# Reordered cross-attention group pipeline (next-group prefetch, evacuation order, residual store and load) and deeper buffering of the expert output gather

A Trainium2 kernel in raw Bass, reviewed for correctness before it was run.

## The reference

~~~python
import numpy as np
import jax
import jax.numpy as jnp
def _softmax(x, axis=-1):
    return jax.nn.softmax(x, axis=axis)
def _gelu(x):
    return jax.nn.gelu(x, approximate=True)
def _silu(x):
    return jax.nn.silu(x)
def _sigmoid(x):
    return jax.nn.sigmoid(x)
def _layernorm(x, axis=-1, eps=1e-05):
    m = jnp.mean(x, axis=axis, keepdims=True)
    v = jnp.var(x, axis=axis, keepdims=True)
    return (x - m) / jnp.sqrt(v + eps)
def _scatter_add(tgt, idx, src, axis=0):
    return tgt.at[idx].add(src)
def _segment_sum(src, seg, n):
    return jax.ops.segment_sum(src, seg, n)
kernel_name = 'mk_perceiver_d1_seqx_r4_4d3fb5'
def setup_inputs(seed: int=0):
    np.random.seed(seed)
    _w = jnp.asarray
    def _rec_inputs():
        import jax
        import jax.numpy as jnp
        _rk = jax.random.key(seed)
        x = 7.22e-05 + 1 * jax.random.normal(jax.random.fold_in(_rk, 1), (128, 32, 256), jnp.float32)
        _lenS = 32 - jax.random.randint(jax.random.fold_in(_rk, 7), (128,), 0, max(1, 32 // 4) + 1, jnp.int32)
        _lenS2 = 257 - jax.random.randint(jax.random.fold_in(_rk, 8), (128,), 0, max(1, 257 // 4) + 1, jnp.int32)
        _ctx_1024P = jax.random.normal(jax.random.fold_in(_rk, 11), (128, 16, 256), jnp.float32)
        _ctx_1024c = jax.random.dirichlet(jax.random.fold_in(_rk, 511), 0.3 * jnp.ones((16,), jnp.float32), (128, 257))
        _ctx_1024t = jnp.einsum('bsk,bkd->bsd', _ctx_1024c, _ctx_1024P)
        _ctx_1024t = _ctx_1024t * jax.lax.rsqrt(jnp.mean(jnp.square(_ctx_1024t)) + 1e-12) * 0.953939
        ctx_1024 = 4.13588e-05 + 0.999923 * (_ctx_1024t + 0.3 * jax.random.normal(jax.random.fold_in(_rk, 611), (128, 257, 256), jnp.float32))
        return (x, ctx_1024)
    x, ctx_1024 = _rec_inputs()
    def _L0_xattn_setup():
        import jax, jax.numpy as jnp
        import numpy as np
        H, D_MODEL, D_K, D_V = (16, 256, 64, 64)
        B, S = (4, 512)
        def _xavier(key, shape):
            fan_in, fan_out = (shape[-2], shape[-1])
            limit = jnp.sqrt(6.0 / (fan_in + fan_out))
            return jax.random.uniform(key, shape, jnp.float32, -limit, limit)
        key = jax.random.key(seed)
        kq, kk, kv, kwq, kwk, kwv, kwo = jax.random.split(key, 7)
        return {'Q': jax.random.normal(kq, (B, S, D_MODEL), jnp.float32), 'K': jax.random.normal(kk, (B, S, D_MODEL), jnp.float32), 'V': jax.random.normal(kv, (B, S, D_MODEL), jnp.float32), 'W_Q': _xavier(kwq, (H, D_MODEL, D_K)), 'W_K': _xavier(kwk, (H, D_MODEL, D_K)), 'W_V': _xavier(kwv, (H, D_MODEL, D_V)), 'W_O': _xavier(kwo, (H * D_V, D_MODEL))}
    _L0_xattn_all = _L0_xattn_setup()
    _L0_xattn_in = {k: v for k, v in _L0_xattn_all.items() if k in ('W_Q', 'W_K', 'W_V', 'W_O')}
    del _L0_xattn_all
    def _L0_attn_setup():
        import jax, jax.numpy as jnp
        import numpy as np
        NUM_HEADS = 16
        D_MODEL = 256
        HEAD_DIM = D_MODEL // NUM_HEADS
        NEG_INF = -1000000000.0
        def alibi_bidirectional_bias(num_heads, seq_len, dtype=jnp.float32):
            half = num_heads // 2
            base = 24.0 ** (1.0 / half)
            slopes = (1.0 / base ** jnp.arange(1, half + 1, dtype=dtype))[:, None, None]
            pos = jnp.arange(seq_len)
            rel = (pos[None, :] - pos[:, None]).astype(dtype)
            neg = jnp.full((seq_len, seq_len), NEG_INF, dtype=dtype)
            fwd = slopes * jnp.tril(rel) + jnp.triu(neg, 1)
            bwd = slopes * jnp.triu(-rel) + jnp.tril(neg, -1)
            return jnp.concatenate([fwd, bwd], axis=0)
        key = jax.random.key(seed)
        ks = jax.random.split(key, 9)
        B, S, D = (2, 512, D_MODEL)
        sc = 1.0 / np.sqrt(D)
        inp = {'x': jax.random.normal(ks[0], (B, S, D), dtype=jnp.float32)}
        inp['Wq'] = jax.random.normal(ks[1], (D, D), dtype=jnp.float32) * sc
        inp['bq'] = jnp.zeros((D,), dtype=jnp.float32)
        inp['Wk'] = jax.random.normal(ks[2], (D, D), dtype=jnp.float32) * sc
        inp['bk'] = jnp.zeros((D,), dtype=jnp.float32)
        inp['Wv'] = jax.random.normal(ks[3], (D, D), dtype=jnp.float32) * sc
        inp['bv'] = jnp.zeros((D,), dtype=jnp.float32)
        inp['Wf'] = jax.random.normal(ks[4], (D, D), dtype=jnp.float32) * sc
        inp['bf'] = jnp.zeros((D,), dtype=jnp.float32)
        return inp
    _L0_attn_all = _L0_attn_setup()
    _L0_attn_in = {k: v for k, v in _L0_attn_all.items() if k in ('Wq', 'bq', 'Wk', 'bk', 'Wv', 'bv', 'Wf', 'bf')}
    del _L0_attn_all
    def _L0_ffn_setup():
        import math
        import jax, jax.numpy as jnp
        import numpy as np
        CAPACITY_FACTOR = 1.25
        key = jax.random.key(seed)
        ks = jax.random.split(key, 5)
        B, S, H, F, E = (4, 1024, 256, 256, 32)
        scale_in = 1.0 / math.sqrt(H)
        scale_mid = 1.0 / math.sqrt(F)
        return {'x': jax.random.normal(ks[0], (B, S, H), dtype=jnp.float32), 'w_router': jax.random.normal(ks[1], (H, E), dtype=jnp.float32) * scale_in, 'w_gate': jax.random.normal(ks[2], (E, H, F), dtype=jnp.float32) * scale_in, 'w_up': jax.random.normal(ks[3], (E, H, F), dtype=jnp.float32) * scale_in, 'w_down': jax.random.normal(ks[4], (E, F, H), dtype=jnp.float32) * scale_mid}
    _L0_ffn_all = _L0_ffn_setup()
    _L0_ffn_in = {k: v for k, v in _L0_ffn_all.items() if k in ('w_router', 'w_gate', 'w_up', 'w_down')}
    del _L0_ffn_all
    return {'x': x, 'ctx_1024': ctx_1024, 'L0_xattn_W_Q': _L0_xattn_in['W_Q'], 'L0_xattn_W_K': _L0_xattn_in['W_K'], 'L0_xattn_W_V': _L0_xattn_in['W_V'], 'L0_xattn_W_O': _L0_xattn_in['W_O'], 'L0_attn_Wq': _L0_attn_in['Wq'], 'L0_attn_bq': _L0_attn_in['bq'], 'L0_attn_Wk': _L0_attn_in['Wk'], 'L0_attn_bk': _L0_attn_in['bk'], 'L0_attn_Wv': _L0_attn_in['Wv'], 'L0_attn_bv': _L0_attn_in['bv'], 'L0_attn_Wf': _L0_attn_in['Wf'], 'L0_attn_bf': _L0_attn_in['bf'], 'L0_ffn_w_router': _L0_ffn_in['w_router'], 'L0_ffn_w_gate': _L0_ffn_in['w_gate'], 'L0_ffn_w_up': _L0_ffn_in['w_up'], 'L0_ffn_w_down': _L0_ffn_in['w_down']}
def reference(x, ctx_1024, L0_xattn_W_Q, L0_xattn_W_K, L0_xattn_W_V, L0_xattn_W_O, L0_attn_Wq, L0_attn_bq, L0_attn_Wk, L0_attn_bk, L0_attn_Wv, L0_attn_bv, L0_attn_Wf, L0_attn_bf, L0_ffn_w_router, L0_ffn_w_gate, L0_ffn_w_up, L0_ffn_w_down):
    import jax
    import jax.numpy as jnp
    def _L0_xattn_ref(Q, K, V, W_Q, W_K, W_V, W_O):
        import jax, jax.numpy as jnp
        import numpy as np
        H, D_MODEL, D_K, D_V = (16, 256, 64, 64)
        B, S = (4, 512)
        def _xavier(key, shape):
            fan_in, fan_out = (shape[-2], shape[-1])
            limit = jnp.sqrt(6.0 / (fan_in + fan_out))
            return jax.random.uniform(key, shape, jnp.float32, -limit, limit)
        q = jnp.einsum('bsm,hmk->bhsk', Q, W_Q)
        k = jnp.einsum('bsm,hmk->bhsk', K, W_K)
        v = jnp.einsum('bsm,hmv->bhsv', V, W_V)
        scale = 1.0 / jnp.sqrt(jnp.asarray(q.shape[-1], q.dtype))
        scores = jnp.einsum('bhqk,bhsk->bhqs', q, k) * scale
        attn = jax.nn.softmax(scores, axis=-1)
        heads = jnp.einsum('bhqs,bhsv->bhqv', attn, v)
        concat = jnp.transpose(heads, (0, 2, 1, 3)).reshape(Q.shape[0], Q.shape[1], -1)
        return concat @ W_O
    def _L0_attn_ref(x, Wq, bq, Wk, bk, Wv, bv, Wf, bf):
        import jax, jax.numpy as jnp
        import numpy as np
        NUM_HEADS = 16
        D_MODEL = 256
        HEAD_DIM = D_MODEL // NUM_HEADS
        NEG_INF = -1000000000.0
        def alibi_bidirectional_bias(num_heads, seq_len, dtype=jnp.float32):
            half = num_heads // 2
            base = 24.0 ** (1.0 / half)
            slopes = (1.0 / base ** jnp.arange(1, half + 1, dtype=dtype))[:, None, None]
            pos = jnp.arange(seq_len)
            rel = (pos[None, :] - pos[:, None]).astype(dtype)
            neg = jnp.full((seq_len, seq_len), NEG_INF, dtype=dtype)
            fwd = slopes * jnp.tril(rel) + jnp.triu(neg, 1)
            bwd = slopes * jnp.triu(-rel) + jnp.tril(neg, -1)
            return jnp.concatenate([fwd, bwd], axis=0)
        B, S, D = x.shape
        H, hd = (NUM_HEADS, HEAD_DIM)
        def heads(y):
            return y.reshape(B, S, H, hd).transpose(0, 2, 1, 3)
        q = heads(x @ Wq + bq)
        k = heads(x @ Wk + bk)
        v = heads(x @ Wv + bv)
        bias = alibi_bidirectional_bias(H, S, x.dtype)
        scores = jnp.einsum('bhqd,bhkd->bhqk', q, k) * (1.0 / np.sqrt(hd)) + bias[None]
        attn = jax.nn.softmax(scores, axis=-1)
        out = jnp.einsum('bhqk,bhkd->bhqd', attn, v)
        out = out.transpose(0, 2, 1, 3).reshape(B, S, D)
        return out @ Wf + bf
    def _L0_ffn_ref(x, w_router, w_gate, w_up, w_down):
        import math
        import jax, jax.numpy as jnp
        import numpy as np
        CAPACITY_FACTOR = 1.25
        B, S, H = x.shape
        E = w_gate.shape[0]
        T = B * S
        C = int(math.ceil(CAPACITY_FACTOR * T / E))
        xt = x.reshape(T, H)
        logits = xt @ w_router
        probs = jax.nn.softmax(logits, axis=-1)
        top1 = jnp.argmax(probs, axis=-1)
        gate = jnp.take_along_axis(probs, top1[:, None], axis=1)[:, 0]
        onehot = jax.nn.one_hot(top1, E, dtype=jnp.int32)
        pos = jnp.cumsum(onehot, axis=0)[jnp.arange(T), top1] - 1
        accepted = pos < C
        slot = jnp.where(accepted, top1 * C + pos, E * C)
        buf = jnp.zeros((E * C + 1, H), dtype=x.dtype).at[slot].set(xt)
        buf = buf[:E * C].reshape(E, C, H)
        g = jnp.einsum('ech,ehf->ecf', buf, w_gate)
        u = jnp.einsum('ech,ehf->ecf', buf, w_up)
        y = jnp.einsum('ecf,efh->ech', jax.nn.silu(g) * u, w_down)
        out_tok = y.reshape(E * C, H)[jnp.clip(slot, 0, E * C - 1)]
        out_tok = jnp.where(accepted[:, None], out_tok * gate[:, None], 0.0)
        return (xt + out_tok).reshape(B, S, H)
    x = x + _L0_xattn_ref(_layernorm(x, axis=-1), ctx_1024, ctx_1024, L0_xattn_W_Q, L0_xattn_W_K, L0_xattn_W_V, L0_xattn_W_O)
    x = x + _L0_attn_ref(_layernorm(x, axis=-1), L0_attn_Wq, L0_attn_bq, L0_attn_Wk, L0_attn_bk, L0_attn_Wv, L0_attn_bv, L0_attn_Wf, L0_attn_bf)
    x = x + _L0_ffn_ref(_layernorm(x, axis=-1), L0_ffn_w_router, L0_ffn_w_gate, L0_ffn_w_up, L0_ffn_w_down)
    return x
_drawn_inputs = setup_inputs
def setup_inputs(seed=0):
    import zlib
    import numpy as np
    out = dict(_drawn_inputs(seed))
    spreads = {'L0_attn_bq': (0.0, 0.564),
     'L0_attn_bk': (0.0, 0.8),
     'L0_attn_bv': (0.0, 0.1),
     'L0_attn_bf': (0.0, 0.1)}
    factors = {}
    for name, (base, spread) in spreads.items():
        noise = np.random.default_rng([zlib.crc32(name.encode()), seed]).standard_normal(out[name].shape)
        drawn = base * np.exp(spread * noise) if base else spread * noise
        out[name] = jnp.asarray(drawn.astype(out[name].dtype))
    for name, factor in factors.items():
        out[name] = (out[name] * factor).astype(out[name].dtype)
    return out
~~~

## The kernel before

This version passed the check below.

Parts that the change does not touch are left out, as marked.

~~~python
from contextlib import ExitStack
import numpy as np
import concourse.bass as bass
from concourse import mybir
F32 = mybir.dt.float32
F32R = mybir.dt.float32r
I32 = mybir.dt.int32
U32 = mybir.dt.uint32
ALU = mybir.AluOpType
ACT = mybir.ActivationFunctionType
AX = mybir.AxisListType
P = 128
NB, SQ, D = 128, 32, 256
KC = D // P
T = NB * SQ
LK = 257
LM = LK - 1
H, DK = 16, 64
NP = H // 2
GB = 8
GT = GB * SQ
G = NB // GB
RT = H * SQ // P
HR = P // SQ
NX = 3 * RT
ZR = 8
EPS = 1e-5
PASSES = ((0, 0), (0, 1), (1, 0))
def fp(ap):
    return ap.bitcast(F32)
def prepare(nc, ins, wq, wkt, wv, wo, cxt, xnt, half, ident, scratch):
    with ExitStack() as ctx:
        def sb(name, shape, dt=F32):
            return ctx.enter_context(nc.sbuf_tensor(name, shape, dt))
        def sem(name):
            return ctx.enter_context(nc.semaphore(name))
# ... lines 37 to 43 left out
        turn = [ctx.enter_context(nc.psum_tensor(f"turn{i}", [P, 512], F32)) for i in range(4)]
# ... lines 45 to 76 left out
        def _(act):
# ... lines 78 to 88 left out
            act.wait_ge(x_turned, 1)
            nc.scalar.activation(xnt[:, 0], x_ps[:, :], ACT.Copy).then_inc(xnt_hi, 1)
            act.wait_ge(w_in[2], 16)
            nc.scalar.activation(wv[:, 0, :], stage[:, 2, :], ACT.Copy).then_inc(w_hi, 1)
# ... lines 93 to 144 left out
def cross_attention(nc, ins, wq, wkt, wv, wo, cxt, xnt, half, ident, scratch):
    with ExitStack() as ctx:
        def sb(name, shape, dt=F32):
            return ctx.enter_context(nc.sbuf_tensor(name, shape, dt))
        def sem(name):
            return ctx.enter_context(nc.semaphore(name))
        def psum(name):
            return [ctx.enter_context(nc.psum_tensor(f"{name}{i}", [P, 512], F32)) for i in range(2)]
# ... lines 153 to 166 left out
        px = sb("px", [P, NX])
        pt = sb("pt", [P, 2, KC, 512], F32R)
        xp = sb("xp", [NX, RT, P], F32R)
        cxg = sb("cxg", [NX, GB, D], F32R)
# ... lines 171 to 173 left out
        s_bank, pt_bank, u_bank, m_bank = psum("s_bank"), psum("pt_bank"), psum("u_bank"), psum("m_bank")
        order = {"s": [], "pt": [], "u": [], "m": []}
        ahead = [("ct", 0), ("q", 0), ("q", 1), ("d", 0), ("d", 1)]
        LB = 5
        early = {7: 0, 11: 1, 13: 2}
        order["m"] += [("q", p) for p in range(2, NP)]
        for h in range(2, H):
            order["su"[h // 2 % 2]].append(("d", h))
            if h in early:
                order["s"].append(("s", 0, early[h]))
        for b in range(GB):
            order["s"] += [("s", b, r) for r in range(RT) if (b, r) not in [(0, r) for r in early.values()]]
            order["pt"] += [("pt", b, c) for c in range(KC)]
            order["u"] += [("u", b, d) for d in range(KC)]
            order["m"] += [("px", b - 1)] * (b >= 1) + [("ct", b + 1)] * (b + 1 < GB) + [("xt", 0), ("xt", 1)] * (b == LB)
        order["m"] += [("px", GB - 1)] + ahead[0:3] + [("out", 0), ("out", 1)]
        for p in range(NP):
            order[("s", "pt")[p % 2]].append(("e", p))
        order["s"] += ahead[3:5]
        assert all(len(o) % 2 == 0 for o in order.values())
        banks = {"s": s_bank, "pt": pt_bank, "u": u_bank, "m": m_bank}
        ring = {what: (name, n) for name, o in order.items() for n, what in enumerate(o)}
        def bank_of(what):
# ... lines 197 to 206 left out
        empties = {name: sem(f"{name}_emptied") for name in order}
        first_fills = {"s": len(order["s"]) - 2, "pt": len(order["pt"]), "u": len(order["u"]), "m": len(order["m"]) - 5}
        def filled(g, what, back=0):
            name, n = ring[what]
# ... lines 211 to 221 left out
        mask_in, cx_in, x_in, x_out, xn_in = sem("mask_in"), sem("g_cx_in"), sem("g_x_in"), sem("g_x_out"), sem("xn_in")
        aggregated, moments, rstd_done, xn_done, xt_hi = sem("aggregated1"), sem("moments1"), sem("rstd_done1"), sem("xn_done1"), sem("xt_hi")
        c_in = [sem(f"c_in{i}") for i in range(2)]
        pad_set, passed, passed_sp = sem("pad_set"), sem("passed1"), sem("passed_sp")
        s_max, p_scaled, p_inv = sem("s_max"), sem("p_scaled"), sem("p_inv")
        ct_hi, q_hi, d_hi, pt_hi, u_hi, e_hi = (sem(f"{n}_hi") for n in ("ct", "q", "d", "pt", "u", "e"))
        c_hi, c_split, ct_last = sem("c_hi"), sem("c_split"), sem("ct_last")
        px_hi, px_done = sem("px_hi"), sem("px_done")
# ... lines 230 to 236 left out
        def _(sp):
            def store_x1(g):
                sp.wait_ge(*emptied(g, ("out", 1)))
                sp.sem_inc(passed_sp, 1)
                sp.dma_start(x1_rows[bass.ds(g, 1)].rearrange("g p c d -> p (g c) d"), xg[:, :, :]).then_inc(x_out, 16)
            def group(g, first=False, last=False):
                for b in range(GB):
                    sp.wait_ge(c_split, (g + 1) * GB + b - 1)
                    sp.sem_inc(passed_sp, 1)
                    if not (first and b < 2):
                        sp.wait_ge(*filled(g, ("ct", two_ago(b)[0]), two_ago(b)[1]))
                        sp.sem_inc(passed_sp, 1)
                    sp.dma_start(craw[:, b % 2, :, :].rearrange("p c d -> p (c d)"),
                                 ctx_rows[bass.ds(g * GB + b, 1), 0:LM * D].rearrange("b (p n) -> (b p) n", p=P)
                                 ).then_inc(c_in[b % 2], 16)
                    if b == 1:
                        if not first:
                            sp.wait_ge(*filled(g, ("xt", 1), 1))
                            sp.sem_inc(passed_sp, 1)
                        sp.dma_start(xn[:, :, :], x_rows[bass.ds(g if last else g + 1, 1)].rearrange("g p c d -> p (g c) d")).then_inc(xn_in, 16)
                        if not first:
                            sp.wait_ge(*filled(g, ("u", GB - 1, KC - 1), 1))
                        for t, part in enumerate((0, 0, 1)):
                            sp.dma_start(fp(cxg[t * RT:(t + 1) * RT, :, :]),
                                         scratch["cx"][part, bass.ds(g * GB, GB), :].partition_broadcast(RT)
                                         ).then_inc(cx_in, 16)
                        if not first:
                            store_x1(g - 1)
                            sp.wait_ge(x_out, g * 16)
                        sp.dma_start(xg[:, :, :], x_rows[bass.ds(g, 1)].rearrange("g p c d -> p (g c) d")).then_inc(x_in, 16)
            sp.dma_start(mask[:, :], ins["mask"]).then_inc(mask_in, 16)
            group(0, first=True)
            with sp.Fori(1, G - 1) as g:
                group(g)
            group(G - 1, last=True)
            store_x1(G - 1)
            sp.wait_ge(x_out, G * 16)
        @block.gpsimd
        def _(pool):
            pool.memset(fp(ct[:, :, :, :, LM + 1:LM + 2]), 0.0).then_inc(pad_set, 1)
            pool.sem_inc(c_split, GB)
            with pool.Fori(0, G) as g:
                def split_c(b):
# ... lines 280 to 282 left out
                def last_row(b):
                    pool.wait_ge(*filled(g, ("s", two_ago(b)[0], RT - 1), two_ago(b)[1]))
                    pool.sem_inc(passed, 1)
                    pool.tensor_copy(ct[:, b % 2, :, :, LM], fp(cxt[:, :, :, bass.ds(g * GB + b, 1)]).rearrange("p a c b -> p a (c b)")).then_inc(ct_last, 1)
                def scale(b):
# ... lines 288 to 290 left out
                def last_prob(b):
                    pool.wait_ge(p_scaled, g * GB + b + 1)
                    pool.wait_ge(*filled(g, ("px", (b - 1) % GB), int(b == 0)))
                    pool.sem_inc(passed, 1)
                    pool.tensor_copy(pxh[:, :], prob[:, b % 2, :, LM]).then_inc(px_hi, 1)
                    pool.wait_ge(px_hi, g * GB + b + 1)
                    pool.sem_inc(passed, 1)
                    pool.tensor_copy(px[:, 0:RT], fp(pxh[:, :]))
                    pool.tensor_copy(px[:, 2 * RT:3 * RT], fp(pxh[:, :]))
# ... lines 300 to 306 left out
                for b in range(GB):
# ... lines 308 to 312 left out
                    if b + 1 < GB:
                        split_c(b + 1)
                    if b == LB - 2:
                        rstd_next()
        @block.scalar
        def _(act):
            act.sem_inc(empties["m"], first_fills["m"] + 2)
            def high(g, out, what, done):
                act.wait_ge(*filled(g, what))
                nc.scalar.activation(out, held(what, out), ACT.Copy).then_inc(done, 1)
            def q_high(g, p):
                high(g, qt[:, p % 2, 0, :], ("q", p), q_hi)
            def d_high(g, h):
                high(g, qu[:, 0, :, :, h, :], ("d", h), d_hi)
            def ct_high(g, b):
                high(g, ct[:, b % 2, 0, :, 0:LM], ("ct", b), ct_hi)
            def group(g, last=False):
                def c_high(b):
# ... lines 331 to 333 left out
                    nc.scalar.activation(cs[:, s, 0, :, :], craw[:, s, :, :], ACT.Copy).then_inc(c_hi, 1)
                def exps(b, r):
                    act.wait_ge(s_max, g * GB * RT + RT * b + r + 1)
                    act.wait_ge(*filled(g, ("px", two_ago(b)[0]), two_ago(b)[1]))
                    nc.scalar.activation(prob[:, b % 2, r, :], bank_of(("s", b, r))[:, 0:LK], ACT.Exp, bias=negmax[:, b % 2, r:r + 1],
                                         accum_out=rowsum[:, b % 2, r:r + 1]).then_inc(empties["s"], 1)
                c_high(0)
                for p in range(2, NP):
                    q_high(g, p)
                    if 2 * p - 3 in early:
                        exps(0, early[2 * p - 3])
                    d_high(g, 2 * p - 2)
                    d_high(g, 2 * p - 1)
                ct_high(g, 1)
                exps(0, early[H - 3])
                d_high(g, H - 2)
                d_high(g, H - 1)
                for b in range(GB + 1):
                    if 0 < b < GB:
                        exps(b, 0)
                        c_high(b)
                        exps(b, 1)
                    if b == LB + 1:
                        for c in range(KC):
                            high(g, xnt[:, 0, c, :], ("xt", c), xt_hi)
                    if b:
                        high(g, pt[:, 0, 0, :], ("pt", b - 1, 0), pt_hi)
                        high(g, pt[:, 0, 1, :], ("pt", b - 1, 1), pt_hi)
                    if 0 < b < GB:
                        exps(b, 2)
                    if b < GB:
                        exps(b, 3)
                    if 0 < b < GB - 1:
                        ct_high(g, b + 1)
                    if b:
                        for d in range(KC):
                            high(g, qu[:, 0, d, b - 1, :, :].rearrange("p h q -> p (h q)"), ("u", b - 1, d), u_hi)
                if not last:
                    ct_high(g + 1, 0)
                    q_high(g + 1, 0)
                for p in range(NP):
                    act.wait_ge(*filled(g, ("e", p)))
                    for s in range(2):
                        r = slice(s * DK, (s + 1) * DK)
                        op = nc.scalar.activation(heads[r, 0, p, :], bank_of(("e", p))[r, s * GT:(s + 1) * GT], ACT.Copy)
                    op.then_inc(e_hi, 1)
                if not last:
                    q_high(g + 1, 1)
                    d_high(g + 1, 0)
                    d_high(g + 1, 1)
            ct_high(0, 0)
            q_high(0, 0)
            q_high(0, 1)
            d_high(0, 0)
            d_high(0, 1)
            with act.Fori(0, G - 1) as g:
                group(g)
            group(G - 1, last=True)
        @block.vector
        def _(dve):
            for name in ("s", "pt", "u"):
                dve.sem_inc(empties[name], first_fills[name] + 2)
            dve.wait_ge(mask_in, 16)
            def low(out, hi, what, hi_sem, hi_count):
                dve.wait_ge(hi_sem, hi_count)
                dve.tensor_tensor(out, held(what, out), fp(hi), ALU.subtract).then_inc(empties_of(what), 1)
            def ct_low(g, b):
                low(ct[:, b % 2, 1, :, 0:LM], ct[:, b % 2, 0, :, 0:LM], ("ct", b), ct_hi, g * GB + b + 1)
            def q_low(g, p):
                low(qt[:, p % 2, 1, :], qt[:, p % 2, 0, :], ("q", p), q_hi, g * NP + p + 1)
            def d_low(g, h):
                low(qu[:, 1, :, :, h, :], qu[:, 0, :, :, h, :], ("d", h), d_hi, g * H + h + 1)
            def group(g, last=False):
                def maxs(b, r):
                    dve.wait_ge(*filled(g, ("s", b, r)))
                    dve.tensor_reduce(negmax[:, b % 2, r:r + 1], bank_of(("s", b, r))[:, 0:LK], AX.X, ALU.max, negate=True).then_inc(s_max, 1)
# ... lines 410 to 412 left out
                def p_low(b, c):
                    low(pt[:, 1, c, :], pt[:, 0, c, :], ("pt", b, c), pt_hi, (g * GB + b) * KC + c + 1)
                def u_low(b, d):
                    hi, lo = (qu[:, i, d, b, :, :].rearrange("p h q -> p (h q)") for i in range(2))
                    low(lo, hi, ("u", b, d), u_hi, (g * GB + b) * KC + d + 1)
                def spread_px(b):
                    dve.wait_ge(*filled(g, ("px", b)))
                    dve.tensor_tensor(xp[:, :, :], bank_of(("px", b))[0:NX, 0:P].unsqueeze(1).broadcast_to([NX, RT, P]),
                                      mask[:, :].unsqueeze(2).broadcast_to([NX, RT, P]), ALU.mult).then_inc(empties["m"], 1)
                for p in range(2, NP):
                    if 2 * p - 3 in early:
                        maxs(0, early[2 * p - 3])
                    q_low(g, p)
                    d_low(g, 2 * p - 2)
                    d_low(g, 2 * p - 1)
                ct_low(g, 1)
                maxs(0, early[H - 3])
                d_low(g, H - 2)
                d_low(g, H - 1)
                for b in range(GB + 1):
                    if 0 < b < GB:
                        maxs(b, 0)
                        maxs(b, 1)
                    if b > 1:
                        u_low(b - 2, 1)
                    if b == LB + 1:
                        for c in range(KC):
                            low(xnt[:, 1, c, :], xnt[:, 0, c, :], ("xt", c), xt_hi, g * KC + c + 1)
                    if 0 < b < GB:
                        maxs(b, 2)
                    if b:
                        p_low(b - 1, 0)
                        spread_px(b - 1)
                    if b < GB:
                        maxs(b, 3)
                    if b:
                        p_low(b - 1, 1)
                    if b < GB:
                        invert(b)
                    if b == 0:
                        dve.wait_ge(p_inv, g * GB + 1)
                        for r in range(RT):
                            op = dve.tensor_scalar(prob[:, 0, r, :], prob[:, 0, r, :], rinv[:, 0, r:r + 1], None, ALU.mult)
                        op.then_inc(p_scaled, 1)
                    if 0 < b < GB - 1:
                        ct_low(g, b + 1)
                    if b == LB - 2:
                        dve.wait_ge(xn_in, (g + 1) * 16)
                        for c in range(KC):
                            dve.bn_stats(stats[:, c, :], xn[:, c, :])
                        dve.drain()
                        for c in range(KC):
                            op = dve.bn_aggr(mean_var[:, c, :], stats[:, c, :])
                        op.then_inc(aggregated, 1)
                        dve.wait_ge(aggregated, g + 1)
                        dve.tensor_scalar(mean_var[:, :, 1], mean_var[:, :, 1], EPS, None, ALU.add).then_inc(moments, 1)
                    if b == LB - 1:
                        dve.wait_ge(rstd_done, g + 1)
                        for c in range(KC):
                            op = dve.tensor_scalar(xn[:, c, :], xn[:, c, :], mean_var[:, c, 0:1], rstd[:, c, :], ALU.subtract, ALU.mult)
                        op.then_inc(xn_done, 1)
                    if b:
                        u_low(b - 1, 0)
                u_low(GB - 1, 1)
                if not last:
                    ct_low(g + 1, 0)
                    q_low(g + 1, 0)
                for p in range(NP):
                    dve.wait_ge(e_hi, g * NP + p + 1)
                    for s in range(2):
                        r = slice(s * DK, (s + 1) * DK)
                        op = dve.tensor_tensor(heads[r, 1, p, :], bank_of(("e", p))[r, s * GT:(s + 1) * GT],
                                               fp(heads[r, 0, p, :]), ALU.subtract)
                    op.then_inc(empties_of(("e", p)), 1)
                if not last:
                    q_low(g + 1, 1)
                    d_low(g + 1, 0)
                    d_low(g + 1, 1)
                dve.wait_ge(x_in, (g + 1) * 16)
                for t in range(KC):
                    dve.wait_ge(*filled(g, ("out", t)))
                    dve.tensor_tensor(xg[:, t, :], bank_of(("out", t))[:, 0:D], xg[:, t, :], ALU.add).then_inc(empties["m"], 1)
            ct_low(0, 0)
            q_low(0, 0)
            q_low(0, 1)
            d_low(0, 0)
            d_low(0, 1)
            with dve.Fori(0, G - 1) as g:
                group(g)
            group(G - 1, last=True)
        @block.tensor
        def _(pe):
            pe.wait_ge(pad_set, 1)
            for name in order:
                pe.sem_inc(fills[name], first_fills[name])
            def product(out, terms, first=True, last=True):
                for i, (w, m) in enumerate(terms):
                    mm = pe.matmul(out, w, m, start=first and i == 0, stop=last and i == len(terms) - 1)
                return mm
            def turn_c(g, b):
                out = bank_of(("ct", b))
                pe.wait_ge(c_in[b % 2], (g * (GB // 2) + b // 2 + 1) * 16)
# ... lines 515 to 519 left out
                mm.then_inc(fills["m"], 1)
            def project_q(g, p):
                pe.wait_ge(*bank_free(g, ("q", p)))
                product(bank_of(("q", p))[:, 0:GT],
                        [(wq[:, i, c * H * DK + p * P:c * H * DK + (p + 1) * P], xnt[:, j, c, :])
                         for i, j in PASSES for c in range(KC)]).then_inc(fills["m"], 1)
            def q_to_context(g, p):
# ... lines 527 to 534 left out
            def group(g, last=False):
# ... lines 536 to 546 left out
                def turn_p(b, c):
                    out = bank_of(("pt", b, c))
                    pe.wait_ge(p_scaled, g * GB + b + 1)
                    pe.wait_ge(*bank_free(g, ("pt", b, c)))
                    for r in range(RT):
                        mm = pe.transpose(out[:, r * P:(r + 1) * P], prob[:, b % 2, r, c * P:(c + 1) * P], ident[:, :])
                    mm.then_inc(fills["pt"], 1)
                def turn_px(b):
                    pe.wait_ge(px_done, g * GB + b + 1)
                    pe.wait_ge(*bank_free(g, ("px", b)))
                    pe.transpose(bank_of(("px", b))[0:NX, 0:P], px[:, :], ident[:, :]).then_inc(fills["m"], 1)
                def attend(b):
                    outs = [bank_of(("u", b, d))[:, :] for d in range(KC)]
                    for c in range(KC):
                        pe.wait_ge(pt_hi, (g * GB + b) * KC + c + 1)
                        for d, out in enumerate(outs):
                            if c == 0 and d == 0:
                                pe.wait_ge(c_split, (g + 1) * GB + b + 1)
                                if b == 0:
                                    pe.wait_ge(cx_in, (g + 1) * 48)
                            if c == 0:
                                pe.wait_ge(*bank_free(g, ("u", b, d)))
                            product(out, [(cs[:, b % 2, i, c, d * P:(d + 1) * P], pt[:, 0, c, :]) for i in range(2)], first=(c == 0), last=False)
                    pe.wait_ge(*emptied(g, ("px", b)))
                    pe.wait_ge(*emptied(g, ("pt", b, KC - 1)))
                    for d, out in enumerate(outs):
                        dd = slice(d * P, (d + 1) * P)
                        product(out, [(cxg[:, b, dd], xp[:, :, :].rearrange("t r n -> t (r n)"))]
                                + [(cs[:, b % 2, 0, c, dd], pt[:, 1, c, :]) for c in range(KC)], first=False).then_inc(fills["u"], 1)
                for p in range(1, NP):
                    if p + 1 < NP:
                        project_q(g, p + 1)
                    q_to_context(g, p)
                    if p == NP - 2:
                        turn_c(g, 1)
                    if 2 * p + 1 in early:
                        scores(0, early[2 * p + 1])
                for b in range(GB + 1):
                    if 0 < b < GB:
# ... lines 586 to 589 left out
                        turn_p(b - 1, 1)
                    if 0 < b < GB:
                        scores(b, 2)
                    if b:
                        turn_px(b - 1)
                    if b < GB:
                        scores(b, 3)
                    if 0 < b < GB - 1:
                        turn_c(g, b + 1)
                    if b:
                        attend(b - 1)
                    if b == LB:
                        pe.wait_ge(xn_done, g + 1)
                        for c in range(KC):
                            pe.wait_ge(*bank_free(g, ("xt", c)))
                            for t in range(KC):
                                mm = pe.transpose(bank_of(("xt", c))[:, t * P:(t + 1) * P], xn[:, t, c * P:(c + 1) * P], ident[:, :])
                            mm.then_inc(fills["m"], 1)
                if not last:
                    turn_c(g + 1, 0)
                    pe.wait_ge(*emptied(g, ("xt", 1)))
                    project_q(g + 1, 0)
                else:
                    pe.sem_inc(fills["m"], 3)
                    pe.sem_inc(empties["m"], 3)
                for p in range(NP):
                    if p == 0:
                        pe.wait_ge(*emptied(g, ("u", GB - 1, KC - 1)))
                    pe.wait_ge(*bank_free(g, ("e", p)))
                    product(bank_of(("e", p))[:, :],
                            [(wv[:, i, c * H * DK + p * P:c * H * DK + (p + 1) * P],
                              qu[:, j, c, :, 2 * p:2 * p + 2, :].rearrange("p b h q -> p h b q"))
                             for i, j in PASSES for c in range(KC)]).then_inc(fills_of(("e", p)), 1)
                if not last:
                    project_q(g + 1, 1)
                    q_to_context(g + 1, 0)
                pe.wait_ge(*emptied(g, ("e", NP - 2)))
                pe.wait_ge(*emptied(g, ("e", NP - 1)))
                for t in range(KC):
                    pe.wait_ge(*bank_free(g, ("out", t)))
                    product(bank_of(("out", t))[:, 0:D],
                            [(heads[:, i, p, t * P:(t + 1) * P], wo[:, j, p * D:(p + 1) * D])
                             for i, j in PASSES for p in range(NP)]).then_inc(fills["m"], 1)
            turn_c(0, 0)
            project_q(0, 0)
            project_q(0, 1)
            q_to_context(0, 0)
            pe.wait_ge(*emptied(0, ("q", 1)))
            pe.sem_inc(fills["m"], 2)
            pe.sem_inc(empties["m"], 2)
            with pe.Fori(0, G - 1) as g:
                group(g)
            group(G - 1, last=True)
EXPERTS, CAP = 32, 160
HS, HD = 16, D // 16
HC = P // HD
SKIP = float(4 * EXPERTS * CAP)
def self_attention(nc, ins, scratch, gate, slot, z, ident):
    with ExitStack() as ctx:
        def sb(name, shape, dt=F32):
            return ctx.enter_context(nc.sbuf_tensor(name, shape, dt))
        def sem(name):
            return ctx.enter_context(nc.semaphore(name))
# ... lines 653 to 676 left out
        rstd2 = sb("rstd2", [P, KC, 1])
        xt = sb("xt", [P, KC, GT])
        xt2 = sb("xt2", [P, KC, GT])
        q_t = sb("q_t", [P, KC, GT])
# ... lines 681 to 705 left out
        bank = [ctx.enter_context(nc.psum_tensor(f"bank{i}", [P, 512], F32)) for i in range(8)]
# ... lines 707 to 733 left out
        HA = 5
        N_W = 7 + 6
# ... lines 736 to 830 left out
        def _(act):
            def copy_xt(i):
                act.wait_ge(xt_full, 1 + i + 1)
                act.wait_ge(v_full, 1 + i)
                nc.scalar.activation(xt[:, :, :].rearrange("p c t -> p (c t)"), xt_b[:, :], ACT.Copy).then_inc(xt_ok, 1)
            def bias_q(i):
                act.wait_ge(q_full, i + 1)
# ... lines 838 to 1202 left out
def experts(nc, ins, scratch, gate, slot, z, ident, out):
    with ExitStack() as ctx:
        def sb(name, shape, dt=F32):
            return ctx.enter_context(nc.sbuf_tensor(name, shape, dt))
        def sem(name):
            return ctx.enter_context(nc.semaphore(name))
        NS = 4
        JR = 2
        PR = CAP // JR
        w = [sb(f"w_expert{n}", [P, NS, KC, D]) for n in range(3)]
        rows = sb("rows", [PR, NS, JR, D])
        bt = sb("bt", [P, NS, KC, CAP])
        ex = sb("ex", [P, NS, KC, CAP])
        act_t = sb("act_t", [P, NS, KC, CAP])
        y = sb("y", [PR, NS, JR, D])
        NG = 2
        TG = 4
        yt = sb("y_rows", [P, NG, TG, D])
        idx = sb("idx", [P, NG, TG], I32)
        gcol = sb("gcol", [P, NG, TG])
        idx_ok, gc_ok, passed = sem("idx_ok"), sem("gc_ok"), sem("passed3")
        bank = [ctx.enter_context(nc.psum_tensor(f"ebank{i}", [P, 512], F32)) for i in range(8)]
        bt_b, g_b, u_b, y_b = bank[0:2], bank[2:4], bank[4:6], bank[6:8]
        w_in = [sem(f"we_in{s}") for s in range(NS)]
        r_in = [sem(f"rows_in{s}") for s in range(NS)]
        y_out = [sem(f"y_out{s}") for s in range(NS)]
        y_in = [sem(f"yr_in{s}") for s in range(NG)]
        o_out = sem("o_out")
        bt_full, bt_ok, gu_full, ex_ok, plus, inv, gate_ok, act_ok, y_full, y_ok, o_ok = (
            sem(n) for n in ("bt_full", "bt_ok", "gu_full", "ex_ok", "plus", "inv", "gated", "act_ok", "y_full", "y_ok", "o_ok"))
        block = ctx.enter_context(nc.Block())
        NR = EXPERTS // NS
        NT = T // P // TG
        o_tiles = out.rearrange("(g b) s d -> g (b s) d", g=G).rearrange("(n k) (c p) d -> n p k c d", p=P, k=TG // KC)
        buf = scratch["buf"].rearrange("(e p j) d -> e p (j d)", p=PR, j=JR)
        yd = scratch["y"].rearrange("(e p j) d -> e p (j d)", p=PR, j=JR)
        started = (*y_out, o_ok)
        @block.sync
        def _(sp):
            for counter in started:
                sp.sem_inc(counter, 1)
            sp.sem_inc(y_full, NS)
            sp.sem_inc(y_ok, 2)
            with sp.Fori(0, NR) as i:
                for s in range(NS):
                    e = i * NS + s
                    sp.wait_ge(y_full, e + 1)
                    sp.dma_start(rows[:, s].rearrange("p j d -> p (j d)"), buf[bass.ds(e, 1)].rearrange("e p n -> (e p) n")).then_inc(r_in[s], 16)
                    for n, name in enumerate(("w_gate", "w_up", "w_down")):
                        sp.dma_start(w[n][:, s].rearrange("p c n -> p (c n)"),
                                     ins[name][bass.ds(e, 1)].rearrange("e (p c) n -> (e p) (c n)", c=KC)).then_inc(w_in[s], 16)
            with sp.Fori(0, NT) as n:
                sp.wait_ge(o_ok, 1 + n + 1)
                sp.dma_start(o_tiles[bass.ds(n, 1)].rearrange("n p k c d -> p (n k c) d"), z[:, bass.ds(n * TG, TG), :]).then_inc(o_out, 16)
            sp.wait_ge(o_out, 16 * NT)
        @block.gpsimd
        def _(pool):
            for s in range(NS):
                pool.wait_ge(y_out[s], 1 + 16 * NR)
            with pool.Fori(0, NT // NG) as i:
                for s in range(NG):
                    n = i * NG + s
                    pool.wait_ge(o_ok, 1 + i * NG)
                    pool.tensor_copy(idx[:, s, :], slot[:, bass.ds(n * TG, TG)]).then_inc(idx_ok, 1)
                    pool.wait_ge(idx_ok, n + 1)
                    pool.sem_inc(passed, 1)
                    for t in range(TG):
                        pool.indirect_dma_start(out=yt[:, s, t, :], out_offset=None, in_=scratch["y"],
                                                in_offset=bass.IndirectOffsetOnAxis(ap=idx[:, s, t:t + 1], axis=0),
                                                bounds_check=EXPERTS * CAP - 1, oob_is_err=False).then_inc(y_in[s], 16)
        @block.scalar
        def _(act):
# ... lines 1275 to 1280 left out
            def store_y(e, s, round):
                act.wait_ge(y_full, NS + e + 1)
                act.wait_ge(y_out[s], 1 + round * 16)
                nc.scalar.activation(y[:, s].rearrange("p j d -> p (j d)"), y_b[s % 2][0:PR, :], ACT.Copy).then_inc(y_ok, 1)
                act.wait_ge(y_ok, 2 + e + 1)
                nc.scalar.dma_start(yd[bass.ds(e, 1)].rearrange("e p n -> (e p) n"), y[:, s].rearrange("p j d -> p (j d)")).then_inc(y_out[s], 16)
            copy_rows(0, 0)
            copy_rows(1, 1)
# ... lines 1289 to 1305 left out
        def _(dve):
            with dve.Fori(0, NR) as i:
                for s in range(NS):
# ... lines 1309 to 1317 left out
                    dve.tensor_tensor(act_t[:, s], u_b[s % 2][:, 0:KC * CAP].rearrange("p (c n) -> p c n", c=KC), ex[:, s], ALU.mult).then_inc(act_ok, 1)
            with dve.Fori(0, NT // NG) as i:
                for s in range(NG):
                    n = i * NG + s
                    dve.tensor_copy(gcol[:, s, :], gate[:, bass.ds(n * TG, TG)]).then_inc(gc_ok, 1)
                    dve.wait_ge(gc_ok, n + 1)
                    dve.wait_ge(y_in[s], (i + 1) * 16 * TG)
                    for t in range(TG):
                        at = bass.ds(n * TG + t, 1)
                        op = dve.scalar_tensor_tensor(out=z[:, at, :].rearrange("p t d -> p (t d)"), in0=yt[:, s, t, :], scalar=gcol[:, s, t:t + 1],
                                                      in1=z[:, at, :].rearrange("p t d -> p (t d)"), op0=ALU.mult, op1=ALU.add)
                    op.then_inc(o_ok, 1)
        @block.tensor
        def _(pe):
# ... lines 1332 to 1371 left out
def cross_weights(nc, ctx):
    def sb(name, shape, dt=F32R):
        return ctx.enter_context(nc.sbuf_tensor(name, shape, dt))
    return dict(wq=sb("w_q", [P, 2, KC * H * DK]), wkt=sb("w_kt", [P, 2, NP, D]), wv=sb("w_v", [P, 2, KC * H * DK]),
                wo=sb("w_o", [P, 2, NP * D]), cxt=sb("c_last_t", [P, 2, KC, NB]),
                xnt=sb("x_norm_t", [P, 2, KC, GT]),
                half=sb("minus_half", [P, KC, 1], F32))
def constants():
# ... lines 1380 to 1389 left out
    return {"ident": np.eye(P, dtype=np.float32),
# ... lines 1391 to 1394 left out
            "rank": np.tile(EXPERTS - np.arange(EXPERTS, dtype=np.float32), (P, 1))}
def perceiver(nc, ins, out):
    scratch = {"cx": nc.dram_tensor("cx_d", (2, NB, D), F32, kind="Internal").ap(),
               "x1": nc.dram_tensor("x1_d", (T, D), F32, kind="Internal").ap(),
               "buf": nc.dram_tensor("buf_d", (EXPERTS * CAP, D), F32, kind="Internal").ap(),
               "y": nc.dram_tensor("y_d", (EXPERTS * CAP, D), F32, kind="Internal").ap()}
    with ExitStack() as ctx:
        ident = ctx.enter_context(nc.sbuf_tensor("identity", [P, P], F32))
        gate = ctx.enter_context(nc.sbuf_tensor("gate", [P, T // P], F32))
        slot = ctx.enter_context(nc.sbuf_tensor("slot", [P, T // P], I32))
# ... lines 1405 to 1408 left out
        z = ctx.enter_context(nc.sbuf_tensor("z_tiles", [P, T // P, D], F32))
# ... lines 1410 to 1420 left out
NAMES = {"x": "x", "ctx_1024": "ctx", "L0_xattn_W_Q": "wq", "L0_xattn_W_K": "wk", "L0_xattn_W_V": "wv", "L0_xattn_W_O": "wo",
# ... lines 1422 to 1424 left out
def kernel(**inputs):
# ... lines 1426 to 1430 left out
    ins = {name: nc.dram_tensor(f"in_{name}", a.shape, mybir.dt.from_np(a.dtype), kind="ExternalInput").ap()
           for name, a in arrays.items()}
    out = nc.dram_tensor("out", (NB, SQ, D), F32, kind="ExternalOutput").ap()
# ... lines 1434 to 1437 left out
~~~

## The change

The change removes stalls at the boundary between cross-attention groups. The next group's first context transpose is issued before the last `attend`, and both of its leading query projections are issued before the value products. Scalar and Vector evacuations are reordered to match, so that the copies the tensor engine needs next come first, and the residual store and load on the sync queue move behind the context loads of `b == 2` and `b == 3`. In the expert stage the gather of result rows gets four buffers instead of two, and each buffer is released as soon as its own tile has been combined.

~~~diff
--- before.py
+++ after.py
@@ -259,10 +259,12 @@
                         for t, part in enumerate((0, 0, 1)):
                             sp.dma_start(fp(cxg[t * RT:(t + 1) * RT, :, :]),
                                          scratch["cx"][part, bass.ds(g * GB, GB), :].partition_broadcast(RT)
                                          ).then_inc(cx_in, 16)
+                    if b == 2 and not first:
+                        store_x1(g - 1)
+                    if b == 3:
                         if not first:
-                            store_x1(g - 1)
                             sp.wait_ge(x_out, g * 16)
                         sp.dma_start(xg[:, :, :], x_rows[bass.ds(g, 1)].rearrange("g p c d -> p (g c) d")).then_inc(x_in, 16)
             sp.dma_start(mask[:, :], ins["mask"]).then_inc(mask_in, 16)
             group(0, first=True)
@@ -344,42 +346,44 @@
                         exps(0, early[2 * p - 3])
                     d_high(g, 2 * p - 2)
                     d_high(g, 2 * p - 1)
                 ct_high(g, 1)
-                exps(0, early[H - 3])
                 d_high(g, H - 2)
                 d_high(g, H - 1)
+                exps(0, early[H - 3])
                 for b in range(GB + 1):
                     if 0 < b < GB:
                         exps(b, 0)
                         c_high(b)
                         exps(b, 1)
+                    if b:
+                        high(g, pt[:, 0, 0, :], ("pt", b - 1, 0), pt_hi)
                     if b == LB + 1:
                         for c in range(KC):
                             high(g, xnt[:, 0, c, :], ("xt", c), xt_hi)
                     if b:
-                        high(g, pt[:, 0, 0, :], ("pt", b - 1, 0), pt_hi)
                         high(g, pt[:, 0, 1, :], ("pt", b - 1, 1), pt_hi)
                     if 0 < b < GB:
                         exps(b, 2)
                     if b < GB:
                         exps(b, 3)
                     if 0 < b < GB - 1:
                         ct_high(g, b + 1)
+                    if b == GB and not last:
+                        ct_high(g + 1, 0)
                     if b:
                         for d in range(KC):
                             high(g, qu[:, 0, d, b - 1, :, :].rearrange("p h q -> p (h q)"), ("u", b - 1, d), u_hi)
                 if not last:
-                    ct_high(g + 1, 0)
                     q_high(g + 1, 0)
+                    q_high(g + 1, 1)
                 for p in range(NP):
                     act.wait_ge(*filled(g, ("e", p)))
                     for s in range(2):
                         r = slice(s * DK, (s + 1) * DK)
                         op = nc.scalar.activation(heads[r, 0, p, :], bank_of(("e", p))[r, s * GT:(s + 1) * GT], ACT.Copy)
                     op.then_inc(e_hi, 1)
                 if not last:
-                    q_high(g + 1, 1)
                     d_high(g + 1, 0)
                     d_high(g + 1, 1)
             ct_high(0, 0)
             q_high(0, 0)
@@ -424,25 +428,26 @@
                         maxs(0, early[2 * p - 3])
                     q_low(g, p)
                     d_low(g, 2 * p - 2)
                     d_low(g, 2 * p - 1)
+                maxs(0, early[H - 3])
                 ct_low(g, 1)
-                maxs(0, early[H - 3])
                 d_low(g, H - 2)
                 d_low(g, H - 1)
                 for b in range(GB + 1):
                     if 0 < b < GB:
                         maxs(b, 0)
                         maxs(b, 1)
                     if b > 1:
                         u_low(b - 2, 1)
-                    if b == LB + 1:
-                        for c in range(KC):
-                            low(xnt[:, 1, c, :], xnt[:, 0, c, :], ("xt", c), xt_hi, g * KC + c + 1)
                     if 0 < b < GB:
                         maxs(b, 2)
                     if b:
                         p_low(b - 1, 0)
+                    if b == LB + 1:
+                        for c in range(KC):
+                            low(xnt[:, 1, c, :], xnt[:, 0, c, :], ("xt", c), xt_hi, g * KC + c + 1)
+                    if b:
                         spread_px(b - 1)
                     if b < GB:
                         maxs(b, 3)
                     if b:
@@ -455,8 +460,10 @@
                             op = dve.tensor_scalar(prob[:, 0, r, :], prob[:, 0, r, :], rinv[:, 0, r:r + 1], None, ALU.mult)
                         op.then_inc(p_scaled, 1)
                     if 0 < b < GB - 1:
                         ct_low(g, b + 1)
+                    if b == GB and not last:
+                        ct_low(g + 1, 0)
                     if b == LB - 2:
                         dve.wait_ge(xn_in, (g + 1) * 16)
                         for c in range(KC):
                             dve.bn_stats(stats[:, c, :], xn[:, c, :])
@@ -474,19 +481,18 @@
                     if b:
                         u_low(b - 1, 0)
                 u_low(GB - 1, 1)
                 if not last:
-                    ct_low(g + 1, 0)
                     q_low(g + 1, 0)
+                    q_low(g + 1, 1)
                 for p in range(NP):
                     dve.wait_ge(e_hi, g * NP + p + 1)
                     for s in range(2):
                         r = slice(s * DK, (s + 1) * DK)
                         op = dve.tensor_tensor(heads[r, 1, p, :], bank_of(("e", p))[r, s * GT:(s + 1) * GT],
                                                fp(heads[r, 0, p, :]), ALU.subtract)
                     op.then_inc(empties_of(("e", p)), 1)
                 if not last:
-                    q_low(g + 1, 1)
                     d_low(g + 1, 0)
                     d_low(g + 1, 1)
                 dve.wait_ge(x_in, (g + 1) * 16)
                 for t in range(KC):
@@ -595,8 +601,10 @@
                     if b < GB:
                         scores(b, 3)
                     if 0 < b < GB - 1:
                         turn_c(g, b + 1)
+                    if b == GB and not last:
+                        turn_c(g + 1, 0)
                     if b:
                         attend(b - 1)
                     if b == LB:
                         pe.wait_ge(xn_done, g + 1)
@@ -605,11 +613,11 @@
                             for t in range(KC):
                                 mm = pe.transpose(bank_of(("xt", c))[:, t * P:(t + 1) * P], xn[:, t, c * P:(c + 1) * P], ident[:, :])
                             mm.then_inc(fills["m"], 1)
                 if not last:
-                    turn_c(g + 1, 0)
                     pe.wait_ge(*emptied(g, ("xt", 1)))
                     project_q(g + 1, 0)
+                    project_q(g + 1, 1)
                 else:
                     pe.sem_inc(fills["m"], 3)
                     pe.sem_inc(empties["m"], 3)
                 for p in range(NP):
@@ -620,9 +628,8 @@
                             [(wv[:, i, c * H * DK + p * P:c * H * DK + (p + 1) * P],
                               qu[:, j, c, :, 2 * p:2 * p + 2, :].rearrange("p b h q -> p h b q"))
                              for i, j in PASSES for c in range(KC)]).then_inc(fills_of(("e", p)), 1)
                 if not last:
-                    project_q(g + 1, 1)
                     q_to_context(g + 1, 0)
                 pe.wait_ge(*emptied(g, ("e", NP - 2)))
                 pe.wait_ge(*emptied(g, ("e", NP - 1)))
                 for t in range(KC):
@@ -1214,9 +1221,9 @@
         bt = sb("bt", [P, NS, KC, CAP])
         ex = sb("ex", [P, NS, KC, CAP])
         act_t = sb("act_t", [P, NS, KC, CAP])
         y = sb("y", [PR, NS, JR, D])
-        NG = 2
+        NG = 4
         TG = 4
         yt = sb("y_rows", [P, NG, TG, D])
         idx = sb("idx", [P, NG, TG], I32)
         gcol = sb("gcol", [P, NG, TG])
@@ -1235,15 +1242,16 @@
         NT = T // P // TG
         o_tiles = out.rearrange("(g b) s d -> g (b s) d", g=G).rearrange("(n k) (c p) d -> n p k c d", p=P, k=TG // KC)
         buf = scratch["buf"].rearrange("(e p j) d -> e p (j d)", p=PR, j=JR)
         yd = scratch["y"].rearrange("(e p j) d -> e p (j d)", p=PR, j=JR)
-        started = (*y_out, o_ok)
+        started = y_out
         @block.sync
         def _(sp):
             for counter in started:
                 sp.sem_inc(counter, 1)
             sp.sem_inc(y_full, NS)
             sp.sem_inc(y_ok, 2)
+            sp.sem_inc(o_ok, NG)
             with sp.Fori(0, NR) as i:
                 for s in range(NS):
                     e = i * NS + s
                     sp.wait_ge(y_full, e + 1)
@@ -1251,9 +1259,9 @@
                     for n, name in enumerate(("w_gate", "w_up", "w_down")):
                         sp.dma_start(w[n][:, s].rearrange("p c n -> p (c n)"),
                                      ins[name][bass.ds(e, 1)].rearrange("e (p c) n -> (e p) (c n)", c=KC)).then_inc(w_in[s], 16)
             with sp.Fori(0, NT) as n:
-                sp.wait_ge(o_ok, 1 + n + 1)
+                sp.wait_ge(o_ok, NG + n + 1)
                 sp.dma_start(o_tiles[bass.ds(n, 1)].rearrange("n p k c d -> p (n k c) d"), z[:, bass.ds(n * TG, TG), :]).then_inc(o_out, 16)
             sp.wait_ge(o_out, 16 * NT)
         @block.gpsimd
         def _(pool):
@@ -1261,9 +1269,9 @@
                 pool.wait_ge(y_out[s], 1 + 16 * NR)
             with pool.Fori(0, NT // NG) as i:
                 for s in range(NG):
                     n = i * NG + s
-                    pool.wait_ge(o_ok, 1 + i * NG)
+                    pool.wait_ge(o_ok, n + 1)
                     pool.tensor_copy(idx[:, s, :], slot[:, bass.ds(n * TG, TG)]).then_inc(idx_ok, 1)
                     pool.wait_ge(idx_ok, n + 1)
                     pool.sem_inc(passed, 1)
                     for t in range(TG):
~~~

## The check

The check is the build for the chip, then a run in the instruction-level simulator with its race detector on. The run must end, and the outputs must be finite and agree with the reference within bounds. The ways it can end:

A. it passes
B. a data race: two accesses to the same memory (SBUF, PSUM or DRAM) that nothing orders, a PSUM bank conflict among them
C. a semaphore race: a wait that different increments can meet, or an increment or clear that is not ordered with a wait and can change what the wait sees
D. deadlock or hang: instructions wait on each other for ever, whether the build finds the cycle, the simulator stops, or the run times out
E. NaN or inf turns up in an output or on the way
F. wrong values: finite, but they differ from the reference by more than the check allows
G. a read of memory that was never written or still holds another tile's data, or an access out of bounds
H. the build refuses the kernel: no space, an operand or instruction that the hardware rules do not allow, or a check of the builder such as low-precision accumulation
I. the chip stops the program with an error

## The review, before the run

**"m" ring order.** The `order` lists are unchanged, so program order must still match them. "m" is q2..q7, ct1, px0, ct2, …, px4, ct6, xt0, xt1, px5, ct7, px6, px7, ct0, q0, q1, out0, out1, which is 28 entries. PE now issues px7, `turn_c(g + 1, 0)`, `attend(7)`, q0, q1, the "e" products, then out0 and out1, so the "m" sequence is the same. DVE empties it as `spread_px(7)`, `ct_low(g + 1, 0)`, q0, q1, outs, and around `LB + 1` as xt0, xt1, px5. Both match. The `not last` guards agree on PE, ACT and DVE, and the `sem_inc(..., 3)` pair still stands in for ct0, q0 and q1 in the last group.

**Bank reuse.** ct0 needs px6 emptied, q0 needs px7, q1 needs ct0, out0 needs q0 and out1 needs q1. Each release precedes its need on DVE without waiting on later PE work. px5 needs xt0: before the moved xt `low`, DVE needs only `scores(6, 2)`, `turn_p(5, 0)` and earlier evacuations, all ahead of `turn_px(5)` on PE.

**"s" ring.** DVE and ACT both increment `empties["s"]`, so their order matters. The prefix is d4 d5 s00 d8 d9 s01 d12 d13 s02 s03. `maxs(0, early[H - 3])` still follows `d_low(13)`, and `exps` waits for `s_max`, so s02 counts after d13. Heads 14 and 15 sit in "u" (7 % 2 = 1), so moving `exps` behind their `d_high` changes no "s" count. PE fills ct1, s02, d14, d15 in that order. d14 and d15 need only d10, d11 and q7, so there is no cycle.

**Early context transpose.** Its DMA waits for `c_split` at (g+2)·8−1, which is split 6 of group g, and for the ct6 fill. Neither depends on `attend(7)`. `ct[:, 0]` was last read by `scores(6, 3)`, which is earlier on PE. The pad and last-row columns are disjoint from `0:LM`.

**Early q1.** `qt[:, 1]` was last read by `q_to_context(g, 7)`, and `xnt` is guarded by `emptied(g, ("xt", 1))`.

**`xg`.** The store waits for `emptied(g - 1, ("out", 1))`, and the load waits for `x_out` at g·16 after g stores. DVE waits for `x_in` at (g+1)·16 only at the end of its group. The `b == 3` context load needs split 1 of that group, far earlier. The cx and xn loads, which `attend` and the norm need, stay at `b == 1`. The tail still stores group G−1 and waits for G·16.

**Expert gather.** NT = 8, NG = 4, two trips. `o_ok` starts at 4, so `pool.wait_ge(o_ok, n + 1)` passes for n = 0..3. For n = 4 it needs 5, which is tile 0 combined, so `yt[:, 0]` and `idx[:, 0]` are free. SP waits for 4+n+1, which is tile n done. `y_in[s]` gets 4·16 = 64 per trip against `(i + 1) * 16 * TG`. Trip 1 cannot add to it before DVE has passed trip 0's wait. DVE's first increment follows a gather that itself waited for SP's start value. `y_full` already uses the same preset pattern with NS.

**Space.** `yt` grows from 8 to 16 KiB per partition. The expert tiles come to about 71 KiB and `z_tiles` to 32 KiB. Even with the 70 KiB of cross weights alive the total is near 173 KiB, under the roughly 208 KiB usable that the Trainium skill's SBUF page gives. Two more semaphores are harmless.

**Least trusted.** Rejected tokens appear to be skipped by `oob_is_err=False`, leaving their `yt` row as it was, and no visible line clears `yt`. The first pass over the slots now covers 2048 tokens instead of 1024. A skip there needs an expert with more than 160 of the first 2048 tokens, where the mean is 64. It also needs those bytes never to have been written by earlier stages. Both together are unlikely.

**Numerics.** Products, splits and accumulation order are unchanged.

Chances: A 88%, B 3%, C 2%, D 3%, E 1.5%, F 1%, G 0.5%, H 0.5%, I 0.5%.

Forecast: A

## The result

The version passed the check.

## Which parts matter

Each of these was run through the same check:

- the change without its part at lines 263 to 356 (from `if not first:`) of the kernel before: read memory that it had not written, or went out of bounds ("RuntimeError: Attempt to read data for sbuf tensor pt (id: 38) accessed memory that's uninitialized")
- the change without its part at lines 360 to 381 (from `high(g, pt[:, 0, 0, :], ("pt", b - 1, 0), pt_hi)`) of the kernel before: failed with a data race ("RaceCondition: Single-core race (core 0) / WRITE(pt) without proper synchronization with prior op WRITE(pt) which is Activation instruction #51, but this WRITE is only synchronized with Activation instructions through #47. / Prior Instruction I-873 : ACT Activation wait:S[pt_filled]>=R[Activation_tmp_870] out=[dt.float32r@pt_set:[[2048, 128], [1, 512]]] in=[dt.float32@pt_bank0_set:[[512, 128], [1, 512]], 0, 1, 0] func=ActivationFunctionType.Copy  update:S[pt_hi]++1")
- the change without its part at lines 1239 to 1265 (from `started = (*y_out, o_ok)`) of the kernel before: passed the check

## Why

**Context transpose before the last `attend`.** Slots in the "m" ring come from `order`, which the change leaves alone. After the last `px` the ring wants `ct0`, `q0`, `q1`, `out0`, `out1`. PE issues `turn_px(7)`, `turn_c(g + 1, 0)`, `attend(7)` and then both projections. DVE runs `spread_px(7)`, `ct_low(g + 1, 0)`, `q_low` for 0 and 1, and the `out` adds. Both sequences match the ring. Moving a step past another "m" step on PE alone or on DVE alone could let one slot's count vouch for another slot (not run).

**The `xt` copies at `b == LB + 1`.** The ring holds `xt0`, `xt1`, `px5`, and `px5` reuses the bank of `xt0`. DVE now does `maxs(b, 2)`, `p_low(b - 1, 0)`, the `xt` subtractions, and then `spread_px(b - 1)`. On PE, `scores(b, 2)` comes before `turn_px(b - 1)`, so everything DVE needs first is already issued. The margin is narrow, because `scores(b, 3)` comes after `turn_px` on PE. With the `xt` subtractions and `spread_px(b - 1)` both behind `maxs(b, 3)`, PE would wait at `turn_px` for the bank while DVE waited for scores queued behind that `turn_px` (not run).

**The two `pt` copies on ACT.** Each `b` from 1 on must give exactly two increments of `pt_hi`, one per half, because DVE and PE wait for `(g * GB + b) * KC + c + 1`. The change moves the first copy ahead of the `xt` copies by one insertion and one deletion. Two runs separate these halves.

- Without lines 263 to 356 the insertion is lost and the deletion stays. Nothing writes `pt[:, 0, 0, :]`. The copy of the other half raises `pt_hi` to 1, and a reader goes on. The tool reports that `pt` "accessed memory that's uninitialized".
- Without lines 360 to 381 the insertion stays and the old copy stays. The same bytes are written twice per `b`, with three increments. The tool reports WRITE(pt) against WRITE(pt); the prior write is an ACT copy out of `pt_bank0` that raises `pt_hi`. That fits the duplicated copy.

**Score banks.** DVE and ACT both raise `empties["s"]`. `exps(0, early[H - 3])` waits for `s_max`, which DVE raises only after `d_low(13)`. Heads 14 and 15 lie in the "u" ring, so placing them before that `exps` does not shift the "s" count.

**`xg`.** The store at `b == 2` waits for `emptied(g, ("out", 1))` of the earlier group. The load at `b == 3` waits for `x_out` at `g * 16`. DVE needs `x_in` only at the end of the group.

**Expert gather.** `o_ok` starts at 4 and Pool waits for `n + 1`. The first four tiles pass at once. Tile 4 needs the value 5, which means DVE has combined tile 0 and is past its `y_in[0]` wait. The run without lines 1239 to 1265 keeps `NG = 4` and restores the start value 1 and the waits `1 + i * NG` and `1 + n + 1`. It passes. There the second trip waits for all four tiles of the first, so the part changes how early a buffer is released, and each set of values is consistent.

**Not settled.** The two failing runs split a move in half, so they show that both halves are needed but not that the new position is. The `xg` and `exps` moves were reverted in the first run, but its failure concerns only `pt`. No run isolates the PE and DVE moves. Most of `filled`, and the definitions of `bank_free` and `scores`, are left out.

## On a chip

The pass says nothing about whether the reordering saves time, and no chip run is shown. The Trainium skill's PSUM page says two engines in one bank and 32-partition quadrant at once raise an error, so on the chip the banks depend on the same fill and empty semaphores that the code uses here. If the gather leaves skipped rows unwritten, they keep whatever `yt` held, and nothing shown says what that is on a chip.

## The review in hindsight

The forecast of A was right. The deciding step was to write out the "m" order as 28 entries and hold the new PE and DVE sequences against it, then do the same for the "s" prefix and for `o_ok` with real values. The `o_ok` count, "For n = 4 it needs 5, which is tile 0 combined", is sound. The run with the older values and four buffers also passes, as its own count predicts.

There is one omission. The review covers the `xt` move on DVE, but never counts `pt_hi`, although the ACT edit takes the first `pt` copy out of one place and puts it in another. Both failing runs land there. The code shows that the count still holds: after the change there is still one `high` for `("pt", b - 1, 0)` and one for `("pt", b - 1, 1)` per `b`, in that order, against waits of `(g * GB + b) * KC + c + 1`.

The doubt about skipped rows in `yt` did not materialise on these inputs. The lines that might settle it are left out.

## What to carry to other kernels

When an instruction is moved, count how often it appears per trip after the edit: the run that lost the insertion read bytes never written, and the run that lost the deletion raced on a double write. A count-based wait does not know which copy raised the semaphore, so check both the number and the order of increments. When a semaphore's start value changes, check every wait on it together; here the new set and the old set each passed with four buffers.
